# A change to a kernel

A Trainium2 kernel in raw Bass. Each change is traced through the code before it is run; then its result is given, and at the end why.

## The inputs

From the reference program:

~~~python
kernel_name = 'mk_early_fusion_d2_tok_img1024_r4_f647a9'
~~~

The reference program's inputs, by name, type and shape:

~~~text
x: float32 [32, 3, 128, 128]
txt: float32 [32, 32, 256]
L0_tok_Wp: float32 [256, 768]
L0_tok_b: float32 [256]
L0_attn_w_down_q: float32 [128, 256]
L0_attn_w_down_kv: float32 [128, 256]
L0_attn_w_up_q: float32 [1024, 128]
L0_attn_w_up_k: float32 [1024, 128]
L0_attn_w_up_v: float32 [1024, 128]
L0_attn_w_out: float32 [256, 1024]
L0_attn_ln_scale: float32 [256]
L0_attn_ln_bias: float32 [256]
L0_ffn_ln1_g: float32 [256]
L0_ffn_ln1_b: float32 [256]
L0_ffn_ln2_g: float32 [256]
L0_ffn_ln2_b: float32 [256]
L0_ffn_Wq: float32 [256, 256]
L0_ffn_bq: float32 [256]
L0_ffn_Wk: float32 [256, 256]
L0_ffn_bk: float32 [256]
L0_ffn_Wv: float32 [256, 256]
L0_ffn_bv: float32 [256]
L0_ffn_Wp: float32 [256, 256]
L0_ffn_bp: float32 [256]
L0_ffn_gate_W: float32 [256, 8]
L0_ffn_gate_b: float32 [8]
L0_ffn_exp_W1: float32 [8, 256, 1024]
L0_ffn_exp_b1: float32 [8, 1024]
L0_ffn_exp_W2: float32 [8, 1024, 256]
L0_ffn_exp_b2: float32 [8, 256]
L1_attn_Wqkvg: float32 [1024, 256]
L1_attn_bqkvg: float32 [1024]
L1_attn_wave_frequency: float32 [16]
L1_attn_wave_damping: float32 [16]
L1_attn_wave_phase: float32 [16]
L1_attn_field_coupling: float32 [16, 16]
L1_attn_Wout: float32 [256, 256]
L1_attn_bout: float32 [256]
L1_ffn_w_gate: int32 [768, 256]
L1_ffn_w_up: int32 [768, 256]
L1_ffn_w_down: int32 [256, 768]
~~~

## The kernel

This version passes the check below. Parts that the changes do not touch are left out, as marked.

~~~python
from contextlib import ExitStack
import numpy as np
import concourse.bass as bass
from concourse import mybir
F32 = mybir.dt.float32
BF16 = mybir.dt.bfloat16
I32 = mybir.dt.int32
U32 = mybir.dt.uint32
ALU = mybir.AluOpType
ACT = mybir.ActivationFunctionType
AX_X = mybir.AxisListType.X
P = 128
B = 32
T = 96
IMG = 64
TXT = 32
D = 256
KD = D // P
GB = 4
G = B // GB
GT = GB * T
# ... lines 22 to 24 left out
DH = 64
NCH = NH // 2
# ... lines 27 to 62 left out
class Ring:
# ... lines 64 to 69 left out
    def before(self, g, m, at_end=False):
        late = self.gap is not None and not (isinstance(g, int) and g == 0 and m < self.gap)
        count = self.base[m % self.n] + (self.per_group // self.n) * g + m // self.n - (self.late // self.n if late else 0)
        return count - (self.gap // self.n if at_end else 0)
    def bank(self, m):
        return self.banks[m % self.n]
    def wait_free(self, eng, g, m, at_end=False):
        eng.wait_ge(self.drained[m % self.n], self.before(g, m, at_end))
    def wait_drained(self, eng, g, m):
        eng.wait_ge(self.drained[m % self.n], self.before(g, m) + 1)
    def wait_filled(self, eng, g, m, at_end=False):
        if m < 0 and isinstance(g, int) and g == 0:
            return
        eng.wait_ge(self.filled[m % self.n], self.before(g, m, at_end) + 1)
    def fill(self, ins, m):
        ins.then_inc(self.filled[m % self.n], 1)
    def drain(self, ins, m):
        ins.then_inc(self.drained[m % self.n], 1)
    def end(self):
        return [x + (self.per_group // self.n) * self.groups for x in self.base]
def program(nc, a, out, upto=9):
    top = ExitStack()
    with top:
# ... lines 93 to 98 left out
        count = [0] * 8
        def ring(first, n, per_group, gap=None, late=2, groups=G):
            ids = range(first, first + n)
            r = Ring([banks[i] for i in ids], [filled[i] for i in ids], [drained[i] for i in ids],
                     [count[i] for i in ids], per_group, gap, late, groups)
            for i, c in zip(ids, r.end()):
                count[i] = c
            return r
# ... lines 107 to 109 left out
        xres = big.take([T, G, GB, D])
# ... lines 111 to 126 left out
        ACTS = {"first": (0, True, h), "second": (1, True, h), "third": (2, False, xres)}
# ... lines 128 to 163 left out
        def ln_vector_rows(v, src, twice, g, l, t_ring, m, at_end=False):
# ... lines 165 to 167 left out
            for b in range(GB):
                if twice:
                    nc.vector.tensor_scalar(xres[:, g, b, :], src[:, g, b, :], mv[:, b, 0:1], lnw[:, 1, b:b + 1],
# ... lines 171 to 175 left out
        def ln_pool_add(pool, add, g, l):
            pool.wait_ge(ln_row, l + 1)
            if add:
                nc.gpsimd.tensor_tensor(h[:, g, :, :], h[:, g, :, :], xres[:, g, :, :], ALU.add).then_inc(ln_added, 1)
            else:
                pool.sem_inc(ln_added, 1)
        def ln_tensor(pe, r, g, l, m, at_end=False):
            pe.wait_ge(ln_row, l + 1)
            for k in range(KD):
                r.wait_free(pe, g, m + k, at_end)
                for b in range(GB):
                    last = nc.tensor.transpose(r.bank(m + k)[:, b * T:(b + 1) * T], zz[:, b, k * P:(k + 1) * P],
                                               ident[0:T, 0:T])
                r.fill(last, m + k)
        def ln_scalar(act, r, g, l, m, which, dst_g, at_end=False):
            if not (isinstance(l, int) and l == 0):
                act.wait_ge(ln_stored, 16 * l)
            for k in range(KD):
                r.wait_filled(act, g, m + k, at_end)
                if which is None:
                    ins = nc.scalar.activation(lnT[:, k, :], r.bank(m + k)[:, 0:GT], ACT.Identity)
                else:
                    ins = nc.scalar.activation(lnT[:, k, :], r.bank(m + k)[:, 0:GT], ACT.Identity,
                                               bias=gb[:, which, 1, k:k + 1], scale=gb[:, which, 0, k:k + 1])
                r.drain(ins, m + k)
                act.wait_ge(r.drained[(m + k) % r.n], r.before(g, m + k, at_end) + 1)
                act.sem_inc(ln_out, 1)
            act.dma_start(hnT[:, :, dst_g, :], lnT[:]).then_inc(ln_stored, 16)
# ... lines 204 to 209 left out
        wB = {n: both.take([P, KD, D]) for n in ("wq2", "wk2", "wv2", "wp2")}
# ... lines 211 to 227 left out
        with ExitStack() as ph:
# ... lines 229 to 235 left out
            re = ring(0, 2, 2)
            rn = ring(2, 2, 2)
            LAST = G // 2 - 1
            block = nc.Block()
            with block:
                @block.sync
                def _(sp):
# ... lines 243 to 256 left out
                def _(pe):
                    def embed(i, s):
                        g = 2 * i + s
                        pe.wait_ge(x_loaded[s % 2], 16 * (i + s // 2) + 16)
                        for p in range(2):
# ... lines 262 to 265 left out
                            re.fill(last, p)
                    def pair(i, more):
                        for s in range(2):
                            if more:
                                embed(i, s + 2)
                            ln_tensor(pe, rn, 2 * i + s, 2 * i + s, 0)
# ... lines 272 to 280 left out
                def _(v):
                    def rows_in(g):
                        for p in range(2):
                            re.wait_filled(v, g, p)
                            for j in range(2):
                                rows = slice(j * IMG, (j + 1) * IMG)
                                last = nc.vector.tensor_tensor(h[0:IMG, g, 2 * p + j, :], re.bank(p)[rows, 0:D],
                                                               posb[rows, :], ALU.add)
                            re.drain(last, p)
# ... lines 290 to 313 left out
                def _(pool):
# ... lines 315 to 325 left out
                def _(act):
                    act.wait_ge(const_ready, 80)
                    ln_scalar(act, rn, 0, 0, 0, 0, 0)
                    with act.Fori(1, G) as g:
                        ln_scalar(act, rn, g, g, 0, 0, g)
# ... lines 331 to 337 left out
        def attention_scalar_exp(act, rs, rt, seq, g, n):
# ... lines 339 to 344 left out
            rs.drain(last, n)
# ... lines 346 to 356 left out
        def attention_tensor_T(pe, rt, seq, g, n):
# ... lines 358 to 362 left out
            rt.fill(last, n)
# ... lines 364 to 376 left out
        with ExitStack() as ph:
# ... lines 378 to 381 left out
            LN_M = 4 * (NCH - 2)
            START_M = 4 * (NCH - 2) + 2
            N_START = 2 + 8 + 2 * GB
            ra = ring(0, 2, N_START, groups=1)
            rp = ring(0, 2, START_M + N_START, LN_M)
            for bank in range(2):
                count[bank] -= N_START // 2
            rs = ring(2, 2, NH)
            rt = ring(4, 1, NH)
            count[5] = 1
            ro = ring(5, 1, GB)
            rv = ring(6, 2, NCH)
            def start_items(g, first):
                return (ra, 0, 0) if first else (rp, g - 1, START_M)
            def proj_item(g, c, i, first):
                if c < 2:
                    r_, gg, m0 = start_items(g, first)
                    return r_, gg, m0 + (2, 8)[c] + i
                m = 4 * (c - 2) + i
                return rp, g, m if m < LN_M else m + 2
            def v_item(g, f, b, first):
                r_, gg, m0 = start_items(g, first)
                return r_, gg, m0 + (14 + b if f else 6 + b if b < 2 else 10 + b)
# ... lines 405 to 410 left out
            with block:
                @block.sync
                def _(sp):
                    for n in wB:
                        sp.dma_start(wB[n][:], a[n]).then_inc(wB_loaded, 16)
                    sp.dma_start(bB[:], a["bB"]).then_inc(wB_loaded, 16)
                    sp.wait_ge(wB_loaded, 16 * len(wB) + 16)
                @block.tensor
                def _(pe):
                    def proj(g, c, i, first):
# ... lines 421 to 423 left out
                        r_.fill(nc.tensor.matmul(r_.bank(m)[:, 0:GT], lhsT, (cq, cq, ckv, ckv)[i][:],
                                                 start=True, stop=True), m)
                    def scores(g, n):
# ... lines 427 to 435 left out
                        rs.fill(last, n)
                    def values(g, c):
# ... lines 438 to 446 left out
                        rv.fill(last, c)
                    def start(g, first, part):
                        r_, gg, m0 = start_items(g, first)
                        if part == "down":
                            for j, name in enumerate(("wdq", "wdkv")):
                                r_.wait_free(pe, gg, m0 + j)
                                for k in range(KD):
                                    last = nc.tensor.matmul(r_.bank(m0 + j)[:, 0:GT], w[name][:, k, :], hnT[:, k, g, :],
                                                            start=(k == 0), stop=(k == KD - 1))
                                r_.fill(last, m0 + j)
# ... lines 457 to 460 left out
                        else:
                            for f, b in V_PARTS[part]:
                                r_, gg, m = v_item(g, f, b, first)
                                r_.wait_free(pe, gg, m)
                                r_.fill(nc.tensor.matmul(r_.bank(m)[0:T, 0:512], ckv[:, b * T:(b + 1) * T],
# ... lines 466 to 471 left out
                    def output(g, b):
                        pe.wait_ge(o_cols, NCH * g + NCH)
                        ro.wait_free(pe, g, b)
                        for c in range(NCH):
                            last = nc.tensor.matmul(ro.bank(b)[0:T, 0:D], oT[:, c, b * T:(b + 1) * T], w["woT"][:, c, :],
                                                    start=(c == 0), stop=(c == NCH - 1))
                        ro.fill(last, b)
# ... lines 479 to 482 left out
                    def body(g, norm, more):
                        for n in range(NH):
                            if n == LN_STEP and norm:
                                ln_tensor(pe, rp, g, G + g - 1, LN_M)
# ... lines 487 to 491 left out
                            if n < GB and norm:
                                output(g - 1, n)
# ... lines 494 to 508 left out
                    for b in range(GB):
                        output(G - 1, b)
                    ln_tensor(pe, rp, G - 1, 2 * G - 1, START_M)
                @block.vector
                def _(v):
                    def rope(g, c, i, first):
# ... lines 515 to 517 left out
                        for j, table in enumerate((("ropeCq", "ropeSq"), ("ropeC", "ropeS"))[i]):
                            r_, gg, m = proj_item(g, c, 2 * i + j, first)
                            r_.wait_filled(v, gg, m)
                            ins = nc.vector.tensor_tensor(
# ... lines 522 to 524 left out
                            r_.drain(ins, m)
                        if i == 1:
# ... lines 527 to 531 left out
                            for hh in range(2):
                                rows = slice(hh * DH, (hh + 1) * DH)
                                last = nc.vector.tensor_tensor(krot[rows, c % 2, hh, :], kprod[rows, 0, :],
                                                               kprod[rows, 1, :], ALU.add)
                            last.then_inc(k_rot, 1)
                    def output(g, b):
                        ro.wait_filled(v, g, b)
                        ro.drain(nc.vector.tensor_tensor(h[:, g, b, :], h[:, g, b, :], ro.bank(b)[0:T, 0:D], ALU.add), b)
                        if b == GB - 1:
                            ro.wait_drained(v, g, b)
                    def body(g, norm, more):
                        for n in range(NH):
                            if norm and n == 6:
                                ln_vector_stats(h, g - 1, G + g - 1)
                            if norm and n == 7:
                                ln_vector_mean(v, G + g - 1)
                            if norm and n == 9:
                                ln_vector_rows(v, h, True, g - 1, G + g - 1, rp, LN_M)
                            if 0 < n <= GB and norm:
                                output(g - 1, n - 1)
# ... lines 552 to 575 left out
                    for b in range(GB):
                        output(G - 1, b)
# ... lines 578 to 580 left out
                    ln_vector_rows(v, h, True, G - 1, l, rp, LN_M)
                @block.gpsimd
                def _(pool):
# ... lines 584 to 591 left out
                    def body(g, norm, more):
                        for n in range(NH):
                            if n % 2 == 0 and n // 2 + 2 < NCH:
                                add_q(g, n // 2 + 2, False)
                            if norm and n == 7:
                                ln_pool_rstd(pool, G + g - 1)
                            if norm and n == 11:
# ... lines 599 to 613 left out
                def _(act):
                    def lagging(g, n):
                        if 0 <= n - LT < NH:
                            attention_scalar_T(act, rt, seq, g, n - LT, lambda c: rv.wait_filled(act, g, c))
                        if 0 <= n - LAV < NH and (n - LAV) % 2 == 1:
                            c = (n - LAV) // 2
                            rv.wait_filled(act, g, c)
                            rv.drain(nc.scalar.activation(oT[:, c, :], rv.bank(c)[:, 0:GT], ACT.Copy), c)
                            rv.wait_drained(act, g, c)
                            act.sem_inc(o_cols, 1)
                    def start(g, first, part):
                        r_, gg, m0 = start_items(g, first)
                        if part == "down":
                            for j, dst in enumerate((cq, ckv)):
                                r_.wait_filled(act, gg, m0 + j)
                                r_.drain(nc.scalar.activation(dst[:], r_.bank(m0 + j)[:, 0:GT], ACT.Copy), m0 + j)
                                r_.wait_drained(act, gg, m0 + j)
                                act.sem_inc(down, 1)
                        elif part in V_PARTS:
                            for f, b in V_PARTS[part]:
                                r_, gg, m = v_item(g, f, b, first)
                                r_.wait_filled(act, gg, m)
                                r_.drain(nc.scalar.activation(V[:, b, f * 512:(f + 1) * 512],
# ... lines 637 to 641 left out
                    def body(g, norm, more):
                        for n in range(NH):
                            if norm and n == LN_STEP:
                                ln_scalar(act, rp, g, G + g - 1, LN_M, 1, g - 1)
                            if norm and n == LAV + 1:
# ... lines 647 to 662 left out
                    ln_scalar(act, rp, G - 1, 2 * G - 1, START_M, 1, G - 1)
# ... lines 664 to 681 left out
        with ExitStack() as ph:
# ... lines 683 to 688 left out
            yT = work.take([P, KD, GT])
# ... lines 690 to 702 left out
            den = work.take([T, GB])
            oh = work.take([T, TOPK, GB, E])
            ohs = work.take([T, GB, E])
            tot = work.take([T, GB, E])
            base = work.take([T, GB, E])
            rk = work.take([T, GB, E])
            picked = work.take([T, TOPK, GB, E])
            pos = work.take([T, GB, TOPK], I32)
            zeros_i = work.take([P, LIST // P])
            assert work.at <= ARENA - (E - 1) * KD * HID
            (w2_loaded, slab_loaded, q_ready, k_ready, kmasked, y_cols, bp_added, zz_stored, h_stored,
             gate_lg, gate_chain, gate_gap, gate_exp, gate_oh, pos_ready, scattered, list_zero, projected, t2) = (
                sem(n) for n in (
                    "w2_loaded", "slab_loaded", "q_ready", "k_ready", "kmasked", "y_cols", "bp_added",
# ... lines 717 to 736 stand in the diff
            GC = 15
            def seq2(g, n):
                return NH * (G + g) + n
            def norm_index(g):
                return 2 * G + g
            block = nc.Block()
            with block:
                @block.sync
                def _(sp):
                    sp.dma_start(slab, hnT[:, :, 0, :]).then_inc(slab_loaded, 16)
                    for n in c2:
                        sp.dma_start(c2[n], a[n]).then_inc(w2_loaded, 16)
                    sp.dma_start(ids, a["ids"]).then_inc(w2_loaded, 16)
                    sp.dma_start(iota8, a["iota8"]).then_inc(w2_loaded, 16)
# ... lines 751 to 754 left out
                    def after(g):
                        sp.wait_ge(ln_row, norm_index(g) + 1)
                        sp.dma_start(rows_d.rearrange("(g b p) d -> g p b d", b=GB, p=T)[g], zz[:]).then_inc(zz_stored, 16)
                        sp.wait_ge(ln_added, norm_index(g) + 1)
# ... lines 759 to 781 left out
                def _(pe):
                    def scores(g, n):
# ... lines 784 to 791 left out
                        rs.fill(last, n)
                    def values(g, j):
                        m = 2 * j // HC
                        if 2 * j % HC == 0:
                            rv.wait_free(pe, g, pair_item(j))
                        pe.wait_ge(att_T, seq2(g, 2 * j + 1) + 1)
                        quad = (j % (HC // 2)) * 2 * DM
                        for b in range(GB):
                            for hh in range(2):
                                n = 2 * j + hh
                                last = nc.tensor.matmul(
                                    rv.banks[m][quad:quad + 2 * DM, b * T:(b + 1) * T], V2[:, b, j, hh, :],
                                    probT[:, n % RING, b * T:(b + 1) * T], start=(hh == 0), stop=(hh == 1))
                        rv.fill(last, pair_item(j))
# ... lines 806 to 812 stand in the diff
                                last = nc.tensor.matmul(rp.bank(m)[0:T, b * E:(b + 1) * E],
                                                        lnT[:, k, b * T:(b + 1) * T], c2["gateW"][:, k, :],
                                                        start=(k == 0), stop=(k == KD - 1))
                        rp.fill(last, m)
# ... lines 817 to 823 stand in the diff
                        rp.fill(nc.tensor.matmul(rp.bank(m)[0:T, GB * E:2 * GB * E], ones, cols, start=True, stop=True), m)
                    def lagging(g, n):
                        if 0 <= n - LT < NH:
                            attention_tensor_T(pe, rt, seq2, g, n - LT)
                        if 0 <= n - LAV < NH and (n - LAV) % 2 == 1:
                            values(g, (n - LAV) // 2)
                    def start(g, first, between):
                        r_, gg, m0 = start_items(g, first)
                        pe.wait_ge(slab_loaded, 16 * g + 16)
                        for m in range(4):
                            r_.wait_free(pe, gg, m0 + m)
                            for k in range(KD):
                                last = nc.tensor.matmul(r_.bank(m)[:, 0:GT],
                                                        wB[("wq2", "wk2")[m // 2]][:, k, (m % 2) * P:(m % 2 + 1) * P],
                                                        slab[:, k, :], start=(k == 0), stop=(k == KD - 1))
                            r_.fill(last, m0 + m)
                            between(m)
                        for j in range(2):
                            r_.wait_free(pe, gg, m0 + 4 + j)
                            for bb in range(2):
                                b = 2 * j + bb
                                for k in range(KD):
                                    last = nc.tensor.matmul(r_.bank(4 + j)[0:T, bb * D:(bb + 1) * D],
                                                            slab[:, k, b * T:(b + 1) * T], wB["wv2"][:, k, :],
                                                            start=(k == 0), stop=(k == KD - 1))
                            r_.fill(last, m0 + 4 + j)
                        r_.wait_filled(pe, gg, m0 + 5)
                        pe.sem_inc(projected, 1)
                        pe.wait_ge(q_ready, KD * g + KD)
                        if first:
# ... lines 854 to 859 stand in the diff
                                ln_tensor(pe, rp, g, norm_index(g - 1), LN_M)
                            if norm and n == GATE1_STEP:
                                gate(g - 1, False)
                            if norm and n == GATE2_STEP:
# ... lines 864 to 893 stand in the diff
                def _(v):
                    def mask_keys(g, n):
                        if n % HC == 0:
                            v.wait_ge(k_ready, KD * g + n // HC + 1)
                        if not (n < 2 and isinstance(g, int) and g == 0):
                            rs.wait_filled(v, g, n - 2)
                        nc.vector.tensor_scalar(kmask[:, n % 2, :], kT[:, n // HC, :], c2["hmask"][:, n % HC:n % HC + 1],
# ... lines 901 to 907 stand in the diff
                            c2["gateb"].unsqueeze(1).broadcast_to([T, GB, E]), ALU.add), m)
                        rp.wait_drained(v, gg, m)
                        v.sem_inc(ln_turn, 1)
                        for b in range(GB):
                            last = nc.vector.max(best[:, b, :], lg[:, b, :])
                        last.then_inc(gate_lg, 1)
                    def gate_index(g):
                        v.wait_ge(gate_lg, 2 * g + 1)
                        v.sem_inc(ln_turn, 1)
                        for b in range(GB):
                            last = nc.vector.max_index(topi[:, b, :], best[:, b, :], lg[:, b, :])
                        last.then_inc(gate_lg, 1)
                        nc.vector.tensor_tensor(gap, best[:, :, 1], best[:, :, 0], ALU.subtract).then_inc(gate_gap, 1)
# ... lines 921 to 924 left out
                        for k in range(TOPK):
                            last = nc.vector.tensor_tensor(
                                oh[:, k], iota8.unsqueeze(1).broadcast_to([T, GB, E]),
                                expert[:, g, :, k].unsqueeze(2).broadcast_to([T, GB, E]), ALU.is_equal)
                        chain(v, g, 2, last)
                        nc.vector.tensor_tensor(ohs, oh[:, 0], oh[:, 1], ALU.add).then_inc(gate_oh, 1)
                    def chain(v, g, k, ins):
                        ins.then_inc(gate_chain, 1)
                        v.wait_ge(gate_chain, GC * g + k)
                    def gate_weights(g):
                        v.wait_ge(gate_exp, g + 1)
                        chain(v, g, 3, nc.vector.tensor_scalar(den, ew, 1.0, None, ALU.add))
                        chain(v, g, 4, nc.vector.reciprocal(weight[:, g, :, 0], den))
# ... lines 938 to 944 stand in the diff
                        chain(v, g, 7, nc.vector.tensor_copy(base[:, 0], total))
                        for b in range(1, GB):
                            chain(v, g, 7 + b, nc.vector.tensor_tensor(base[:, b], base[:, b - 1], tot[:, b - 1], ALU.add))
# ... lines 948 to 954 stand in the diff
                        for k in range(TOPK):
                            last = nc.vector.tensor_tensor(picked[:, k], oh[:, k], rk, ALU.mult)
                        chain(v, g, 12, last)
                        for k in range(TOPK):
                            last = nc.vector.tensor_reduce(rank[:, g, :, k], picked[:, k], AX_X, ALU.add)
                        chain(v, g, 13, last)
                    def gate_place(g):
                        v.wait_ge(places_free, g + 1)
                        chain(v, g, 14, nc.vector.scalar_tensor_tensor(
                            pos, expert[:, g], float(CAP), rank[:, g], ALU.mult, ALU.add))
                        chain(v, g, 15, nc.vector.tensor_copy(ids_g, ids[:, g]))
                        v.sem_inc(pos_ready, 1)
                    def start(g):
# ... lines 968 to 980 stand in the diff
                                mask_keys(g, n + 2)
# ... lines 982 to 987 stand in the diff
                                gate_index(g - 1)
                            if norm and n == GATE1_STEP + 2:
                                gate_onehot(g - 1)
                            if norm and n == GATE2_STEP:
                                gate_weights(g - 1)
                            if norm and n == GATE2_STEP + 1:
                                gate_base(g - 1, False)
                            if norm and n == GATE2_STEP + 2:
                                gate_rank(g - 1, False)
                            if norm and n == GATE2_STEP + 3:
# ... lines 998 to 1013 stand in the diff
                    nc.vector.memset(ones, 1.0).then_inc(t2, 1)
                    v.wait_ge(w2_loaded, 16 * (len(c2) + 3))
                    nc.vector.tensor_copy(identb, ident[0:T, 0:T]).then_inc(t2, 1)
                    nc.vector.tensor_copy(causalb, c2["causal"].unsqueeze(1).broadcast_to([T, GB, T])).then_inc(t2, 1)
                    v.wait_ge(t2, 4)
                    start(0)
                    body(0, False, True)
# ... lines 1021 to 1026 stand in the diff
                    v.wait_ge(zz_stored, 16 * (G - 1) + 1)
                    ln_vector_rows(v, xres, False, G - 1, l, rp, LN_M)
                    gate_top(G - 1, True)
                    gate_index(G - 1)
                    gate_onehot(G - 1)
                    gate_weights(G - 1)
                    gate_base(G - 1, True)
                    gate_rank(G - 1, True)
                    gate_place(G - 1)
                @block.gpsimd
                def _(pool):
                    def scatter(g):
                        pool.wait_ge(pos_ready, g + 1)
                        pool.sem_inc(dma_turn, 1)
                        for b in range(GB):
                            for k in range(TOPK):
                                nc.gpsimd.indirect_dma_start(
                                    list_d, bass.IndirectOffsetOnAxis(ap=pos[:, b, k:k + 1], axis=0),
                                    ids_g[:, b:b + 1], None).then_inc(scattered, 16)
                        pool.wait_ge(scattered, 16 * TOPK * GB * (g + 1))
                        pool.sem_inc(places_free, 1)
                    def body(g, norm):
# ... lines 1049 to 1055 stand in the diff
                                ln_pool_add(pool, True, g - 1, norm_index(g - 1))
                        if norm:
                            scatter(g - 1)
                    pool.wait_ge(w2_loaded, 16 * (len(c2) + 3))
                    pool.wait_ge(list_zero, 16)
                    pool.sem_inc(places_free, 1)
                    body(0, False)
                    with pool.Fori(1, G) as g:
                        body(g, True)
                    ln_pool_rstd(pool, norm_index(G - 1), twice=False)
                    ln_pool_add(pool, True, G - 1, norm_index(G - 1))
                    scatter(G - 1)
                @block.scalar
                def _(act):
# ... lines 1070 to 1076 left out
                    def lagging(g, n):
                        if 0 <= n - LT < NH:
                            attention_scalar_T(act, rt, seq2, g, n - LT, pair(g))
                        if 0 <= n - LAV < NH and (n - LAV) % HC == HC - 1:
                            m = (n - LAV) // HC
                            rv.wait_filled(act, g, pair_item(n_pairs * m + n_pairs - 1))
                            nc.scalar.activation(yT[:, m, :], rv.banks[m][:, 0:GT], ACT.Identity,
                                                 bias=bB[:, 2, m:m + 1]).then_inc(rv.drained[m], n_pairs)
                            act.wait_ge(rv.drained[m], rv.before(g, m) + n_pairs)
                            act.sem_inc(y_cols, 1)
                    def start(g, first, between):
                        r_, gg, m0 = start_items(g, first)
                        if not first:
                            rs.wait_filled(act, g - 1, NH - 1)
                        for m in range(4):
                            dst, done, bias = (qT, q_ready, bB[:, 0, m % 2:m % 2 + 1]) if m < 2 else (
                                kT, k_ready, bB[:, 1, m % 2:m % 2 + 1])
                            r_.wait_filled(act, gg, m0 + m)
                            r_.drain(nc.scalar.activation(dst[:, m % 2, :], r_.bank(m)[:, 0:GT], ACT.Identity, bias=bias), m)
                            r_.wait_drained(act, gg, m0 + m)
                            act.sem_inc(done, 1)
                            between(m)
                        for j in range(2):
                            r_.wait_filled(act, gg, m0 + 4 + j)
                            src = r_.bank(4 + j)[0:T, :].rearrange("p (b n h d) -> p b n h d", b=2, n=NCH, h=2)
                            for bb in range(2):
                                for hh in range(2):
                                    last = nc.scalar.activation(
                                        V2[:, 2 * j + bb, :, hh, hh * DM:(hh + 1) * DM], src[:, bb, :, hh, :], ACT.Copy)
                            r_.drain(last, 4 + j)
                        attention_scalar_exp(act, rs, rt, seq2, g, 0)
                    def body(g, norm, more):
                        for n in range(NH):
                            if norm and n == LN2_STEP:
                                ln_scalar(act, rp, g, norm_index(g - 1), LN_M, 2, g - 1)
                            if norm and n == GATE1_STEP + 3:
                                act.wait_ge(gate_gap, g)
                                nc.scalar.activation(ew, gap, ACT.Exp).then_inc(gate_exp, 1)
                            if n + 1 < NH:
                                attention_scalar_exp(act, rs, rt, seq2, g, n + 1)
                            lagging(g, n)
                        if more:
                            start(g + 1, False, lambda k: lagging(g, NH + k))
                        else:
                            for k in range(4):
                                lagging(g, NH + k)
                    act.wait_ge(w2_loaded, 16 * (len(c2) + 3))
                    act.wait_ge(t2, 2)
                    start(0, True, lambda k: None)
                    body(0, False, True)
                    with act.Fori(1, G - 1) as g:
# ... lines 1128 to 1134 stand in the diff
        AHEAD = 4
        QUADS = TILES // AHEAD
        b2 = low.take([P, E, D])
        b1 = high.take([P, E, HID])
        route = Space(arena, low.at, BIG)
        X = high.take([P, AHEAD, D])
        xT = high.take([P, 2, KD, P])
        yt = high.take([P, 2, D])
        mid = low.take([P, 2, HID])
        midT = low.take([P, 2, KH, P])
        idx = high.take([P, AHEAD], I32)
        n1 = route.take([T, E])
        n1i = route.take([T, E], I32)
        n2i = route.take([T, E], I32)
# ... lines 1149 to 1168 left out
        rx = ring(0, 2, 4, groups=QUADS)
        r1 = ring(2, 2, 8, groups=QUADS)
        rm = ring(4, 2, 8, groups=QUADS)
        r2 = ring(6, 2, 4, groups=QUADS)
        block = nc.Block()
        with block:
            @block.sync
            def _(sp):
# ... lines 1177 to 1202 left out
            def _(pool):
# ... lines 1204 to 1217 left out
            def _(pe):
                def rows(i, s):
# ... lines 1220 to 1224 left out
                    rx.fill(last, s)
                def hidden(i, s):
# ... lines 1227 to 1229 left out
                    for f in range(2):
# ... lines 1231 to 1236 left out
                        r1.fill(last, m)
                def turn(i, s):
                    pe.wait_ge(gelu_done, AHEAD * i + s + 1)
                    for f in range(2):
# ... lines 1241 to 1245 left out
                        rm.fill(last, m)
                def result(i, s):
# ... lines 1248 to 1256 left out
                    r2.fill(last, s)
                pe.wait_ge(routed, ROUTE)
                rows(0, 0)
                rows(0, 1)
# ... lines 1261 to 1264 left out
                with pe.Fori(0, QUADS - 1) as i:
                    for s in range(AHEAD):
                        rows(i, s + 2)
# ... lines 1268 to 1270 left out
                for s in range(AHEAD):
                    if s + 2 < AHEAD:
                        rows(QUADS - 1, s + 2)
# ... lines 1274 to 1278 left out
            def _(v):
# ... lines 1280 to 1315 left out
                def add_b1(i, s):
# ... lines 1317 to 1320 left out
                    for f in range(2):
                        m = 2 * s + f
                        r1.wait_filled(v, i, m)
                        r1.drain(vec.tensor_tensor(mid[:, s % 2, f * 512:(f + 1) * 512], r1.bank(m)[:, 0:512],
                                                   b1[:, bass.ds(e, 1), f * 512:(f + 1) * 512], ALU.add), m)
                def midT_out(i, s):
# ... lines 1327 to 1330 left out
                    rm.drain(vec.tensor_copy(midT[:, s % 2, 4:8, :].rearrange("p k t -> p (k t)"), rm.bank(m)[:, 0:512]), m)
                def add_b2(i, s):
# ... lines 1333 to 1336 left out
                    r2.drain(vec.tensor_tensor(yt[:, s % 2, :], r2.bank(s)[:, 0:D], b2[:, bass.ds(e, 1), :], ALU.add), s)
# ... lines 1338 to 1353 left out
            def _(act):
                def rows_out(i, s):
# ... lines 1356 to 1361 left out
                    rx.drain(last, s)
# ... lines 1363 to 1369 left out
                def midT_out(i, s):
# ... lines 1371 to 1374 left out
                    rm.drain(nc.scalar.activation(midT[:, s % 2, 0:4, :].rearrange("p k t -> p (k t)"),
                                                  rm.bank(m)[:, 0:512], ACT.Copy), m)
                def step(i, s, rows, more):
                    if rows:
# ... lines 1379 to 1540 left out
        class Norm:
# ... lines 1542 to 1576 left out
            def tensor_turn(self, pe, g):
                pe.wait_ge(self.row, g + 1)
                for k in range(KD):
# ... lines 1580 to 1583 left out
                    self.r.fill(last, k)
            def scalar_out(self, act, g):
                for k in range(KD):
                    self.r.wait_filled(act, g, k)
                    self.r.drain(nc.scalar.activation(self.dst[:, k, :], self.r.bank(k)[:, 0:GT], ACT.Copy), k)
                self.r.wait_drained(act, g, KD - 1)
        rb = ring(0, 4, 8)
        rc = ring(4, 2, 8)
        first = Norm("first", ring(6, 1, 2), slab)
        second = Norm("second", ring(7, 1, 2), lnT)
        block = nc.Block()
        with block:
            @block.sync
            def _(sp):
# ... lines 1598 to 1617 left out
            def _(pe):
                def keys_values(g):
                    pe.wait_ge(slab_ready, g + 1)
                    for b in range(GB):
# ... lines 1622 to 1625 left out
                        rb.fill(last, b)
                def queries_gates(g):
                    for j in range(4):
# ... lines 1629 to 1634 left out
                        rb.fill(last, m)
                def turn(g, head, tail):
# ... lines 1637 to 1639 left out
                    for k in range(2):
# ... lines 1641 to 1645 left out
                        rc.fill(last, k)
# ... lines 1647 to 1650 left out
                    for k in range(KD):
# ... lines 1652 to 1655 left out
                        rc.fill(last, 2 + k)
# ... lines 1657 to 1660 left out
                    for i in range(KD):
# ... lines 1662 to 1665 left out
                        rc.fill(last, 4 + i)
# ... lines 1667 to 1670 left out
                    for j in range(2):
                        rc.wait_free(pe, g, 6 + j)
                        for bb in range(2):
                            b = 2 * j + bb
                            for k in range(KD):
                                last = nc.tensor.matmul(rc.bank(6 + j)[0:T, bb * D:(bb + 1) * D],
                                                        f[:, k, b * T:(b + 1) * T], wout[:, k, :],
                                                        start=(k == 0), stop=(k == KD - 1))
                        rc.fill(last, 6 + j)
# ... lines 1680 to 1694 left out
            def _(v):
# ... lines 1696 to 1706 left out
                def keys_values(g):
                    for b in range(GB):
# ... lines 1709 to 1711 left out
                        rb.drain(vec.tensor_tensor(kv[:, b, :], rb.bank(b)[0:T, 0:512], bias4[:, D:3 * D], ALU.add), b)
# ... lines 1713 to 1724 left out
                def turn(g, head, ahead, more, tail):
# ... lines 1726 to 1734 left out
                    for k in range(KD):
# ... lines 1736 to 1738 left out
                        rc.drain(vec.tensor_tensor(f[:, k, :], qg[:, k, :], rc.bank(4 + k)[:, 0:GT], ALU.mult), 4 + k)
# ... lines 1740 to 1746 left out
                    for j in range(2):
                        rc.wait_filled(v, g, 6 + j)
                        rows = h[:, g, 2 * j:2 * j + 2, :]
                        rc.drain(vec.tensor_tensor(rows, rows, rc.bank(6 + j)[0:T, :].rearrange("p (b d) -> p b d", b=2),
# ... lines 1751 to 1776 left out
            def _(act):
# ... lines 1778 to 1788 left out
                def queries(g):
                    if not is0(g):
                        act.wait_ge(qg_ready, g)
                    for k in range(KD):
# ... lines 1793 to 1796 left out
                        rb.drain(nc.scalar.activation(rq[:, k, :], src, ACT.Relu, bias=biasqg[:, k:k + 1]), m)
                    for k in range(KD):
                        m = 6 + k
                        rb.wait_filled(act, g, m)
                        rb.drain(nc.scalar.activation(gq[:, k, :], rb.bank(m)[:, 0:GT], ACT.Sigmoid,
# ... lines 1802 to 1805 left out
                def turn(g, head, tail):
                    if head:
                        slab_out(g + 1)
                    for k in range(2):
                        rc.wait_filled(act, g, k)
                        rc.drain(nc.scalar.activation(
                            conv.rearrange("p b (j d) -> p b j d", d=DM)[:, :, k * HC:(k + 1) * HC, :],
                            rc.bank(k)[0:T, :].rearrange("p (j b d) -> p b j d", j=HC, b=GB), ACT.Copy), k)
                    for k in range(KD):
                        rc.wait_filled(act, g, 2 + k)
                        rc.drain(nc.scalar.activation(convT[:, k, :], rc.bank(2 + k)[:, 0:GT], ACT.Copy), 2 + k)
# ... lines 1817 to 1839 left out
            def _(pool):
# ... lines 1841 to 1876 left out
        ru = ring(0, 4, 2 * KF)
        rd = ring(4, 4, 4, groups=G // 2)
        block = nc.Block()
        with block:
            @block.tensor
            def _(pe):
                def up(i, s):
                    g = 2 * i + s
                    for c in range(KF):
                        for j, w_ in enumerate((wg, wu)):
# ... lines 1887 to 1891 left out
                            ru.fill(last, m)
                def down(i, s):
                    g = 2 * i + s
                    pe.wait_ge(hid_ready, KF * g + KF)
                    for j in range(2):
# ... lines 1897 to 1899 left out
                        for bb in range(2):
                            b = 2 * j + bb
                            for c in range(KF):
                                last = nc.tensor.matmul(rd.bank(m)[0:T, bb * D:(bb + 1) * D],
                                                        hid[:, s % 2, c, b * T:(b + 1) * T], wd[:, c, :],
                                                        start=(c == 0), stop=(c == KF - 1))
                        rd.fill(last, m)
# ... lines 1907 to 1915 left out
            def _(act):
                def gates(g):
                    for c in range(KF):
# ... lines 1919 to 1922 left out
                        ru.drain(nc.scalar.activation(sg[:, c % 2, :], ru.bank(m)[:, 0:GT], ACT.Silu), m)
# ... lines 1924 to 1927 left out
            def _(v):
                def mul(i, s):
# ... lines 1930 to 1932 left out
                    for c in range(KF):
# ... lines 1934 to 1936 left out
                        ru.drain(nc.vector.tensor_tensor(hid[:, s % 2, c, :], sg[:, c % 2, :], ru.bank(m)[:, 0:GT],
# ... lines 1938 to 1940 left out
                def add(i, s):
                    g = 2 * i + s
                    for j in range(2):
                        m = 2 * s + j
                        rd.wait_filled(v, i, m)
                        rows = h[:, g, 2 * j:2 * j + 2, :]
                        rd.drain(nc.vector.tensor_tensor(rows, rows, rd.bank(m)[0:T, :].rearrange("p (b d) -> p b d", b=2),
# ... lines 1948 to 1960 left out
            def _(sp):
# ... lines 1962 to 1965 left out
def final(nc, sem, h, out):
    out_stored = sem("dbg_stored")
    with nc.Block() as block:
        @block.sync
        def _(sp):
# ... lines 1971 to 1973 left out
def layouts(x, txt, i):
# ... lines 1975 to 2015 left out
    for k, s in (("wq2", "Wq"), ("wk2", "Wk"), ("wv2", "Wv"), ("wp2", "Wp")):
# ... lines 2017 to 2056 left out
~~~

## The check

Each version is built for the chip and then run in the instruction-level simulator with its race detector on. The run must end, and the outputs must be finite and agree with the reference within bounds. A version can fail by a data race, a semaphore race, a deadlock, NaN or inf, wrong values, a read of memory that it has not written, or a refusal by the build. The simulator fills memory that was never written with NaN and refuses most reads of bytes that still belong to an earlier tile.

## Change 1, to the kernel above

~~~diff
--- before.py
+++ after.py
@@ -717,20 +717,17 @@
                     "zz_stored", "h_stored", "gate_lg", "gate_chain", "gate_gap", "gate_exp", "gate_oh",
                     "pos_ready", "scattered", "list_zero", "projected", "t2"))
             places_free = sem("places_free")
-            LN_M, GATE_M, START_M, N_START = 0, 2, 4, 6
-            LN2_STEP, GATE1_STEP, GATE2_STEP = 5, 8, 12
-            OUT_M, OUT_LAST = START_M + N_START, START_M
+            LN_M, GATE_M, START_M, N_START = 2, 4, 6, 6
+            LN2_STEP, GATE1_STEP, GATE2_STEP = 6, 8, 12
             ra = ring(0, 2, N_START, groups=1)
-            rp = ring(0, 2, START_M + N_START + 2, 0, 4)
-            for bank in range(2):
-                count[bank] += (4 - 4 - N_START) // 2
+            rp = ring(0, 2, START_M + N_START, 0, START_M)
             rs = ring(2, 2, NH)
             rt = ring(4, 2, NH)
             rv = ring(6, 2, NCH)
             def start_items(g, first):
                 return (ra, 0, 0) if first else (rp, g - 1, START_M)
             def norm_items(g, last):
-                return (rp, g, OUT_LAST + 2) if last else (rp, g + 1, 0)
+                return (rp, g, START_M) if last else (rp, g + 1, 0)
             n_pairs = NCH // KD
             def pair_item(j):
                 return 2 * (j % n_pairs) + j // n_pairs
@@ -806,7 +803,7 @@
                     def gate(g, last_):
                         pe.wait_ge(ln_out, 2 * norm_index(g) + 2)
                         _, gg, m0 = norm_items(g, last_)
-                        m = m0 + 2
+                        m = m0 + GATE_M
                         rp.wait_free(pe, gg, m)
                         for b in range(GB):
                             for k in range(KD):
@@ -817,7 +814,7 @@
                     def prefix(g, last_):
                         pe.wait_ge(gate_oh, g + 1)
                         _, gg, m0 = norm_items(g, last_)
-                        m = m0 + 3
+                        m = m0 + GATE_M + 1
                         rp.wait_free(pe, gg, m)
                         cols = ohs.rearrange("p b e -> p (b e)")
                         nc.tensor.matmul(rp.bank(m)[0:T, 0:GB * E], c2["tri"], cols, start=True, stop=True)
@@ -854,6 +851,17 @@
                             pe.wait_ge(w2_loaded, 16 * (len(c2) + 3))
                             pe.wait_ge(t2, 4)
                         scores(g, 0)
+                    def output(g, j, last_):
+                        pe.wait_ge(y_cols, KD * g + KD)
+                        _, gg, m0 = norm_items(g, last_)
+                        rp.wait_free(pe, gg, m0 + j)
+                        for bb in range(2):
+                            b = 2 * j + bb
+                            for k in range(KD):
+                                last = nc.tensor.matmul(rp.bank(j)[0:T, bb * D:(bb + 1) * D],
+                                                        yT[:, k, b * T:(b + 1) * T], wB["wp2"][:, k, :],
+                                                        start=(k == 0), stop=(k == KD - 1))
+                        rp.fill(last, m0 + j)
                     def body(g, norm, more):
                         for n in range(NH):
                             if norm and n == LN2_STEP:
@@ -864,30 +872,22 @@
                                 prefix(g - 1, False)
                             if n + 1 < NH:
                                 scores(g, n + 1)
+                            if norm and n < 2:
+                                output(g - 1, n, False)
                             lagging(g, n)
                         if more:
                             start(g + 1, False, lambda k: lagging(g, NH + k))
                         else:
                             for k in range(4):
                                 lagging(g, NH + k)
-                        pe.wait_ge(y_cols, KD * g + KD)
-                        m0 = OUT_M if more else OUT_LAST
-                        for j in range(2):
-                            m = m0 + j
-                            rp.wait_free(pe, g, m)
-                            for bb in range(2):
-                                b = 2 * j + bb
-                                for k in range(KD):
-                                    last = nc.tensor.matmul(rp.bank(m)[0:T, bb * D:(bb + 1) * D],
-                                                            yT[:, k, b * T:(b + 1) * T], wB["wp2"][:, k, :],
-                                                            start=(k == 0), stop=(k == KD - 1))
-                            rp.fill(last, m)
                     start(0, True, lambda k: None)
                     body(0, False, True)
                     with pe.Fori(1, G - 1) as g:
                         body(g, True, True)
                     body(G - 1, True, False)
-                    ln_tensor(pe, rp, G - 1, norm_index(G - 1), OUT_LAST + 2)
+                    for j in range(2):
+                        output(G - 1, j, True)
+                    ln_tensor(pe, rp, G - 1, norm_index(G - 1), START_M + LN_M)
                     gate(G - 1, True)
                     prefix(G - 1, True)
                 @block.vector
@@ -901,7 +901,7 @@
                                                 None, ALU.mult).then_inc(kmasked, 1)
                     def gate_top(g, last_):
                         _, gg, m0 = norm_items(g, last_)
-                        m = m0 + 2
+                        m = m0 + GATE_M
                         rp.wait_filled(v, gg, m)
                         rp.drain(nc.vector.tensor_tensor(
                             lg, rp.bank(m)[0:T, 0:GB * E].rearrange("p (b e) -> p b e", b=GB),
@@ -938,7 +938,7 @@
                         chain(v, g, 5, nc.vector.tensor_tensor(weight[:, g, :, 1], weight[:, g, :, 0], ew, ALU.mult))
                     def gate_base(g, last_):
                         _, gg, m0 = norm_items(g, last_)
-                        m = m0 + 3
+                        m = m0 + GATE_M + 1
                         rp.wait_filled(v, gg, m)
                         chain(v, g, 6, nc.vector.tensor_copy(
                             tot, rp.bank(m)[0:T, GB * E:2 * GB * E].rearrange("p (b e) -> p b e", b=GB)))
@@ -948,7 +948,7 @@
                         chain(v, g, 11, nc.vector.tensor_tensor(total, base[:, GB - 1], tot[:, GB - 1], ALU.add))
                     def gate_rank(g, last_):
                         _, gg, m0 = norm_items(g, last_)
-                        m = m0 + 3
+                        m = m0 + GATE_M + 1
                         rp.drain(nc.vector.tensor_tensor(
                             rk, rp.bank(m)[0:T, 0:GB * E].rearrange("p (b e) -> p b e", b=GB), base, ALU.add), m)
                         rp.wait_drained(v, gg, m)
@@ -968,13 +968,21 @@
                         mask_keys(g, 0)
                         mask_keys(g, 1)
                         attention_vector_max(v, rs, seq2, g, 0)
+                    def output(g, j, last_):
+                        _, gg, m0 = norm_items(g, last_)
+                        v.wait_ge(bp_added, g + 1)
+                        rp.wait_filled(v, gg, m0 + j)
+                        rows = xres[:, g, 2 * j:2 * j + 2, :]
+                        rp.drain(nc.vector.tensor_tensor(
+                            rows, rows, rp.bank(j)[0:T, :].rearrange("p (b d) -> p b d", b=2), ALU.add), m0 + j)
+                        rp.wait_drained(v, gg, m0 + j)
                     def body(g, norm, more):
                         for n in range(NH):
-                            if norm and n == 1:
+                            if norm and n == 2:
                                 ln_vector_stats(xres, g - 1, norm_index(g - 1))
-                            if norm and n == 2:
+                            if norm and n == 3:
                                 ln_vector_mean(v, norm_index(g - 1))
-                            if norm and n == 4:
+                            if norm and n == 5:
                                 v.wait_ge(zz_stored, 16 * (g - 1) + 1)
                                 ln_vector_rows(v, xres, False, g - 1, norm_index(g - 1), rp, LN_M)
                             if n + 2 < NH:
@@ -982,6 +990,8 @@
                             if n + 1 < NH:
                                 attention_vector_max(v, rs, seq2, g, n + 1)
                             attention_vector_sum(v, rs, seq2, g, n)
+                            if norm and n < 2:
+                                output(g - 1, n, False)
                             if norm and n == GATE1_STEP:
                                 gate_top(g - 1, False)
                             if norm and n == GATE1_STEP + 1:
@@ -998,16 +1008,6 @@
                                 gate_place(g - 1)
                         if more:
                             start(g + 1)
-                        v.wait_ge(bp_added, g + 1)
-                        m0 = OUT_M if more else OUT_LAST
-                        for j in range(2):
-                            m = m0 + j
-                            rp.wait_filled(v, g, m)
-                            rows = xres[:, g, 2 * j:2 * j + 2, :]
-                            rp.drain(nc.vector.tensor_tensor(
-                                rows, rows, rp.bank(m)[0:T, :].rearrange("p (b d) -> p b d", b=2), ALU.add), m)
-                        for j in range(2):
-                            rp.wait_drained(v, g, m0 + j)
                     nc.vector.memset(zeros_i, 0.0).then_inc(t2, 1)
                     nc.vector.memset(V2, 0.0)
                     nc.vector.memset(total, 0.0)
@@ -1021,6 +1021,8 @@
                     with v.Fori(1, G - 1) as g:
                         body(g, True, True)
                     body(G - 1, True, False)
+                    for j in range(2):
+                        output(G - 1, j, True)
                     l = norm_index(G - 1)
                     ln_vector_stats(xres, G - 1, l)
                     ln_vector_mean(v, l)
@@ -1049,7 +1051,7 @@
                         nc.gpsimd.tensor_tensor(xres[:, g], xres[:, g], c2["bpb"].unsqueeze(1).broadcast_to([T, GB, D]),
                                                 ALU.add).then_inc(bp_added, 1)
                         for n in range(NH):
-                            if norm and n == 3:
+                            if norm and n == 4:
                                 ln_pool_rstd(pool, norm_index(g - 1), twice=False)
                             attention_pool_norm(pool, seq2, g, n)
                             if norm and n == 7:
@@ -1128,7 +1130,7 @@
                         body(g, True, True)
                     body(G - 1, True, False)
                     l = norm_index(G - 1)
-                    ln_scalar(act, rp, G - 1, l, OUT_LAST + 2, 2, G - 1)
+                    ln_scalar(act, rp, G - 1, l, START_M + LN_M, 2, G - 1)
                     act.wait_ge(gate_gap, G)
                     nc.scalar.activation(ew, gap, ACT.Exp).then_inc(gate_exp, 1)
                     act.wait_ge(ln_stored, 16 * (l + 1))
~~~

### Trace

1. Hunks, in order.
 - Constants: LN_M 0→2, GATE_M 2→4, START_M 4→6, LN2_STEP 5→6. OUT_M and OUT_LAST go. `rp` becomes `ring(0, 2, START_M + N_START, 0, START_M)` on PSUM banks 0 and 1. The loop `count[bank] += (4 - 4 - N_START) // 2` is removed. `norm_items` last base becomes START_M.
 - PE `gate` and `prefix`: item numbers m0+4 and m0+5.
 - PE `output(g, j, last_)`: new, reads yT and `wB["wp2"]`, fills `rp`. The block at the end of `body` goes, with its `y_cols` wait moved. Body steps 0 and 1 now run output(g-1); the tail runs both outputs, then `ln_tensor` at START_M + LN_M.
 - Vector gate_top, gate_base and gate_rank: item numbers. New vector `output` on xres; stats, mean and rows each move one step later; the old tail block goes.
 - Pool: rstd at step 4. Scalar: last `ln_scalar` item base.

2. Item arithmetic of the new `rp`. B = 32 and GB = 4, so G = 8. Let X be the count of bank 0 or 1 before `ra`. `ra` has per_group 6 over 2 banks and one group, so after it the count is X+3, which is rp's base. per_group is 12, late is 6 and gap is 0, so `before` gives X+3+6g+m//2-3 = X+6g+m//2.

3. First trips. start(0) uses `ra`: 3 drains per bank, X+3. start(1) uses (rp, 0, 6): before is X+3, which matches, and it leaves X+6. Body 1 output(0) uses (rp, 1, 0) and (rp, 1, 1): X+6, a match. LN items 2 and 3: X+7. Gate and prefix items 4 and 5: X+8. start(2) uses (rp, 1, 6): X+9. All consistent.

4. Middle and last trips. Body 4: items 0 to 5 expect X+24 to X+26, and start(5) as (rp, 4, 6) expects X+27. Body 7: items expect X+42 to X+44, with no start after. The tail uses (rp, 7, 6): output X+45, LN at item 8 X+46, gate and prefix at 10 and 11 X+47. Inside this phase the waits meet the real counts. After the last drain each bank stands at X+48.

5. Does the program's bookkeeping also reach X+48? `end()` returns `x + (self.per_group // self.n) * self.groups`, which is X+3 + 6*8 = X+51, and `ring` stores that in `count`. `end()` does not take off `late`. Actual rp drains per bank are 7 starts * 3 + 8 norms * 3 = 45, not 48: group 0 never uses items 0 to 5. So `count[0]` and `count[1]` are 3 too high.

6. Was the removed loop doing that job? In the old code, rp drains per bank were 7*3 starts + 8 outputs + 8*2 norm items = 45, while per_group 12 gave 48. The removed adjustment was (4-4-6)//2 = -3, giving X+48, exactly the actual total. The same idiom stands in the first attention phase, `count[bank] -= N_START // 2`. The new item layout still has 45 drains against 48 booked, so the correction is still owed and nothing in the diff supplies it; the full hunk runs on from `rp` to `rs`, `rt`, `rv` with no change to `count`.

7. Who uses the stale count? The next phase builds `rx = ring(0, 2, 4, groups=QUADS)`, whose base is `count[0]`, `count[1]`, and whose `drained` and `filled` are the same semaphores. rx passes no gap, so before(0, 0) is X+51. A `wait_free` on that ring needs drained[0] >= X+51 while the semaphore holds X+48. rows(0, 0) on PE is the first user; its body before `rx.fill(last, s)` is left out, as is the scalar side before `rx.drain(last, s)`. If PE waits for a free bank it stops there, since the only drains that could raise the count follow its fill. If PE did not wait, the scalar side's `wait_filled` would need filled[0] >= X+52, and two fills reach only X+50. Either printed helper stops the phase. Lines 1149 to 1168 are also left out; a reset there would have made the old correction wrong, because `count` must match semaphores that are at X+48.

8. Does anything fail before that phase? Is yT overwritten while output(g-1) reads it? Scalar writes yT only after `rv.wait_filled` of the last pair, filled by PE `values` issued after steps 0 and 1. The Trainium skill states that matmuls start and complete in program order, so the reads end first.

9. Can the moved `pe.wait_ge(y_cols, KD * g + KD)` lock? Body 1 step 0 has g argument 0 and waits for 2. Scalar raises y_cols in `lagging`, run for group 0 by `between(m)` within start(1) at the latest; PE's matching `values` also run there before its step 0. Scores for step 1 are already issued, so vector and scalar have their next work.

10. Vector `output`: does it see the bias added? `v.wait_ge(bp_added, g + 1)` closes the pool write of xres[:, g]. `rp.wait_drained(v, gg, m0 + j)` after each add precedes stats at step 2, so the statistics read finished sums. One PSUM input and SBUF for the rest is legal for this engine.

11. `rp.bank(j)` against m0+j: m0 is 0 or 6, both even, so bank and semaphore agree. Step order: mean at 3, pool rstd at 4, rows at 5, `ln_tensor` at 6, gate at 8; each later stage follows its producer, with ln_row and ln_out still gating. Tail: outputs, then stats, on vector, and outputs, then LN, on PE, pair up.

12. Weighing. The riskiest new accesses, xres and yT, close inside the phase. The fault is the dropped correction of `count` for banks 0 and 1: it is arithmetic and holds on every schedule. The forecast is that attention finishes and the expert phase then waits forever for drain or fill counts three higher than ever produced, so a deadlock is expected.

Verdict before the run: it deadlocks (chance of passing: 4 in 100).

### Result

The version deadlocked.

~~~text
DeadlockException: Deadlock detected!
simulate(): machine quiescent with 11 timeline(s) still parked — deadlock:
  Core 0: PE waits for DVE, DVE waits for PE.
  The program has branches, so an instruction said to be still to come may never run.
  Core 0: PE is stuck at I-7758 (Matmult, kernel.py:1225): drained0 (Sem108) is 232 and must be >= 235. DVE I-10551 (TensorTensor, kernel.py:1714) would add 1, but comes 287 instructions after I-12562, where DVE is stuck; 21 more instructions would add to it.
  Core 0: DVE is stuck at I-12562 (FusedRegOps, just before kernel.py:1326): filled2 (Sem102) is 136 and must be >= 137. PE I-7793 (Matmult, kernel.py:1236) would add 1, but comes 13 instructions after I-7758, where PE is stuck; 29 more instructions would add to it.
  Core 0: PL is stuck at I-7727 (EventSemaphore, just before kernel.py:1211): filled0 (Sem100) is 232 and must be >= 236. PE I-7759 (Matmult, kernel.py:1225) would add 1, but comes 1 instruction after I-7758, where PE is stuck; 25 more instructions would add to it.
  Core 0: ACT is stuck at I-9651 (Activation, kernel.py:1362): filled0 (Sem100) is 232 and must be >= 236. PE I-7759 (Matmult, kernel.
~~~

## Trying a fix

Steps 5 to 7 found it: `drained0` is 232, X+48, while PE's Matmult must see 235, X+51. The repair must take 3 off `count[0]` and `count[1]` after `rp` is built, for the START_M items that group 0 never uses.

~~~diff
--- before.py
+++ after.py
@@ -722,4 +722,6 @@
             ra = ring(0, 2, N_START, groups=1)
             rp = ring(0, 2, START_M + N_START, 0, START_M)
+            for bank in range(2):
+                count[bank] -= START_M // 2
             rs = ring(2, 2, NH)
             rt = ring(4, 2, NH)
~~~

With 3 taken off per bank, `rx` starts from 232 on banks 0 and 1, the value the semaphores hold, and later rings inherit the right bases. `rp` copied its own base before the subtraction, so the attention waits keep their counts. The remaining risk is a wrong value that the deadlock hid; the attention phase already ran through without a reported race, so that risk looks small. Chance of passing: 93 in 100.

The patched version passed the check.

The run confirms the deadlock is gone and the outputs agree; the patched version was not run on a chip. The patch cures the fault: it changes only the host-side `count`, adds no wait, and keeps the moved outputs and the new item layout. It gives up nothing of the change. The first attention phase already has its own correction, `count[bank] -= N_START // 2`, so it needs no mending.

## Why change 1 failed

The rule comes from the code: rings of successive phases share the semaphores of a bank, so a ring's base must equal the increments really made, while `end()` books `per_group` items for every group, used or not. The line `count[bank] += (4 - 4 - N_START) // 2` protected the next phase before the change. A chip would hang too (not run): the debugging page of the Trainium skill lists unsatisfiable semaphore waits as a cause of hangs.

The trace in hindsight. The forecast was right, by the right cause; steps 5 to 7 decided it. One side remark in step 7 is loose: "two fills reach only X+50". The two calls printed before the loop, `rows(0, 0)` and `rows(0, 1)`, fill banks 0 and 1 once each, so they would bring `filled[0]` to X+49; either count falls short of X+52. Step 7 left open whether PE waits for a free bank, in left-out lines; the message settles that it does, and that no left-out line resets `count`.

To carry over. When a change alters the items of a ring or removes a correction of `count`, recount the real fills and drains per bank against what `end()` books, whichever group skips items, and check that the next ring on those banks starts from the real count.
